# A change to a kernel

A Trainium2 kernel in raw Bass. Each change is traced through the code before it is run; then its result is given, and at the end why.

## The inputs

The reference program's inputs, by name, type and shape:

~~~text
L0_attn_X: float32 [4, 1024, 256]
L0_attn_Wq: float32 [256, 256]
L0_attn_Wk: float32 [256, 256]
L0_attn_Wv: float32 [256, 256]
L0_attn_Wo: float32 [256, 256]
L0_ffn_SU_ug: float32 [256]
L0_ffn_SU_dp: float32 [1024]
L0_ffn_Wscale_ug: float32 [2048]
L0_ffn_Wscale_dp: float32 [256]
L0_ffn_W_up: float32 [1024, 256]
L0_ffn_W_gate: float32 [1024, 256]
L0_ffn_W_down: float32 [256, 1024]
~~~

## The kernel

This version passes the check below. Parts that the changes do not touch are left out, as marked.

~~~python
import concourse.bass as bass
from concourse import mybir
from contextlib import ExitStack
F32 = mybir.dt.float32
F32R = mybir.dt.float32r
BF16 = mybir.dt.bfloat16
ALU = mybir.AluOpType
ACT = mybir.ActivationFunctionType
AX = mybir.AxisListType
P = 128
B, T, D, H, DH = 4, 1024, 256, 16, 16
INTER = 1024
SCALE = DH ** -0.5
EPS = 1e-5
CH = 512
NTOK = B * T
NCHUNK = NTOK // CH
TPC = CH // P
DC = D // P
IB = INTER // P
TB = T // P
HG = 4
NG = H // HG
NU = B * NG
NPAIR = HG // 2
SLOT = 64
NEG = -1.0e30
class Sem:
    def __init__(self, handle, ahead=0):
        self.handle, self.ahead = handle, ahead
    def wait(self, eng, count):
        eng.wait_ge(self.handle, count + self.ahead)
    def wait_apart(self, eng, count, passed):
        self.wait(eng, count)
        eng.sem_inc(passed.handle, 1)
    def by(self, ins, n=1):
        ins.then_inc(self.handle, n)
        return ins
    def give(self, eng):
        if self.ahead:
            eng.sem_inc(self.handle, self.ahead)
class Chain:
    def __init__(self, eng, handle):
        self.eng, self.handle, self.base, self.per, self.k, self.it = eng, handle, 0, 0, 0, 0
    def link(self, ins):
        ins.then_inc(self.handle, 1)
        self.k += 1
        self.eng.wait_ge(self.handle, self.it * self.per + (self.base + self.k))
    def link_apart(self, ins, passed):
        self.link(ins)
        self.eng.sem_inc(passed.handle, 1)
    def enter(self, it, per):
        self.it, self.per = it, per
        self.base += self.k
        self.k = 0
    def leave(self, iterations):
        assert self.k == self.per, (self.k, self.per)
        self.base += self.per * iterations
        self.it, self.per, self.k = 0, 0, 0
def ffn_block(nc, ps, io, scr):
    x_d = io["x"].rearrange("(c t p) d -> c p t d", t=TPC, p=P)
    ctx = ExitStack()
    with ctx:
        sb = lambda name, shape, dt=F32: ctx.enter_context(nc.sbuf_tensor(name, shape, dt))
        sem = lambda name, ahead=0: Sem(ctx.enter_context(nc.semaphore(name)), ahead)
# ... lines 66 to 89 left out
        NHB = 4
# ... lines 91 to 93 left out
        rsb = lambda name, shape, dt=F32: raw.enter_context(nc.sbuf_tensor(name, shape, dt))
# ... lines 95 to 122 left out
        passed = sem("passed")
        dve_chain = ctx.enter_context(nc.semaphore("dve_chain"))
        block = ctx.enter_context(nc.Block())
        def load_x(eng, c, par):
            eng.dma_start(x_sb[:, par], x_d[c]).then_inc(x_in[par].handle, 16)
        @block.sync
        def _(eng):
            for s in (*qkv_out, *y_out):
                s.give(eng)
            load_x(eng, 0, 0)
            load_x(eng, 1, 1)
            with eng.Fori(0, NCHUNK // 2) as it:
                for par in range(2):
                    c = it * 2 + par
                    xn_ok.wait_apart(eng, c + 1, passed)
                    load_x(eng, (c + 2) % NCHUNK, par)
                    rot_ok.wait_apart(eng, TPC * (c + 1), passed)
                    v_ok.wait_apart(eng, TPC * (c + 1), passed)
                    eng.dma_start(scr["qkv"][it, :, :, TPC * par:TPC * (par + 1), :].rearrange("g p t n -> p g t n"),
                                  qkv[par][:, :, :, :]).then_inc(qkv_out[par].handle, 16)
                    y_ok.wait_apart(eng, c + 1, passed)
                    eng.dma_start(scr["gate"][c].rearrange("o p n -> p o n"), y_sb[:, par]).then_inc(y_out[par].handle, 16)
            for par in range(2):
                qkv_out[par].wait(eng, 16 * NCHUNK // 2)
                y_out[par].wait(eng, 16 * NCHUNK // 2)
                x_in[par].wait(eng, 16 * (NCHUNK // 2 + 1))
        @block.gpsimd
        def _(eng):
            def rsqrt(n):
                var_ok.wait(eng, n)
                rstd_ok.by(eng.tensor_tensor(rstd[:, :], var_eps[:, :], minus_half[:, :], op=ALU.pow))
            rsqrt(1)
            with eng.Fori(0, NCHUNK) as c:
                rsqrt(c + 2)
        @block.tensor
        def _(pe):
            def transposes(n, par):
                xn_ok.wait(pe, n + 1)
                for d in range(DC):
                    for t in range(TPC):
                        last = pe.transpose(ps[:, 6 + d, t * P:(t + 1) * P], xn[:, t, d * P:(d + 1) * P], ident[:, :])
                xt_ok.by(last)
            def split_product(out, terms):
                for n, (lhs, rhs) in enumerate(terms):
                    last = pe.matmul(out, lhs, rhs, start=(n == 0), stop=(n == len(terms) - 1))
                return last
# ... lines 169 to 187 left out
            def down(c, ib):
# ... lines 189 to 194 left out
                for o in range(DC):
                    cols = slice(o * P, (o + 1) * P)
                    for k, (w, h) in enumerate(((wd_hi, hid_hi), (wd_hi, hid_lo), (wd_lo, hid_hi))):
                        last = pe.matmul(ps[:, 4 + o, :], w[:, ib, cols], h[:, r, :],
                                         start=(ib == 0 and k == 0), stop=(ib == IB - 1 and k == 2))
                down_ok.by(last)
            transposes(0, 0)
# ... lines 202 to 225 left out
        def _(act):
            v_ok.give(act)
            y_ok.give(act)
            def take_xh(n, par):
                xt_ok.wait(act, n + 1)
                xh_ok.by(act.copy(xh[par][:, :, :], ps[:, 6:8, :]))
            def take_v(c, par, t):
                qkv_ok.wait(act, TPC * c + t + 1)
                if t == 0:
                    qkv_out[par].wait(act, 8 * (c - par))
                v_ok.by(act.copy(qkv[par][:, :, t, 2 * HG * DH:],
                                 ps[:, 7, 0:D].rearrange("p (g n) -> p g n", g=NG)))
            take_xh(0, 0)
            with act.Fori(0, NCHUNK // 2) as it:
                for par in range(2):
                    c = it * 2 + par
                    for ib in range(IB):
                        n = IB * c + ib
                        gu_ok.wait(act, n + 1)
                        silu_ok.by(act.activation(silu[:, ib % 2, :], ps[:, 2 * (ib % 2) + 1, :], ACT.Silu,
                                                  scale=ws_ug[:, IB + ib:IB + ib + 1]))
                        hid_ok.wait(act, n + 1)
                        down_ok.wait(act, n - NHB + 1)
                        hh_ok.by(act.copy(hid_hi[:, ib % NHB, :], hid[:, ib % 2, :]))
                        if ib == 1:
                            take_v(c, par, 0)
                        if ib == 3:
                            take_v(c, par, 1)
                        if ib == 5:
                            take_xh(c + 1, 1 - par)
                    take_v(c, par, 2)
                    take_v(c, par, 3)
                    down_ok.wait(act, IB * (c + 1))
                    y_out[par].wait(act, 8 * (c - par))
                    for o in range(DC):
                        last = act.activation(y_sb[:, par, o, :], ps[:, 4 + o, :], ACT.Silu, scale=ws_dp[:, o:o + 1])
                    y_ok.by(last)
        @block.vector
        def _(dve):
# ... lines 265 to 269 left out
            def layernorm(n, par, nth):
                x_in[par].wait(dve, 16 * (nth + 1))
                for t in range(TPC):
                    last = dve.bn_stats(stats[:, t, :], x_sb[:, par, t, :])
                ch.link_apart(last, passed)
                for t in range(TPC):
                    last = dve.bn_aggr(moments[:, t, :], stats[:, t, :])
# ... lines 277 to 283 left out
            def take_xl(n, par):
                xt_ok.wait(dve, n + 1)
                xh_ok.wait(dve, n + 1)
                xl_ok.by(dve.tensor_tensor(xl[par][:, :, :], ps[:, 6:8, :], xh[par][:, :, :].bitcast(F32), op=ALU.subtract))
            def rotate(c, par, t):
# ... lines 289 to 303 left out
                for k in range(2):
                    half = slice(k * H, (k + 1) * H)
                    dst = qkv[par][:, :, t, k * HG * DH:(k + 1) * HG * DH]
                    last = dve.tensor_tensor(dst,
                                             rot_a[:, half, :].rearrange("p (g h) d -> p g (h d)", g=NG),
                                             rot_b[:, half, :].rearrange("p (g h) d -> p g (h d)", g=NG), op=ALU.add)
                rot_ok.by(last)
            layernorm(0, 0, 0)
# ... lines 312 to 337 left out
def prep_weights(nc, ps, io, sb, ident, had, cos, sin, su_ug, su_dp, ws_ug, ws_dp,
                 wqkv_hi, wqkv_lo, wug_hi, wug_lo, wd_hi, wd_lo, minus_half):
    ctx = ExitStack()
    with ctx:
        sem = lambda name: Sem(ctx.enter_context(nc.semaphore(name)))
# ... lines 343 to 355 left out
        NUG = DC * 2 * INTER // CH
        ND = IB * D // CH
        LOADS = 8
        block = ctx.enter_context(nc.Block())
        @block.sync
        def _(eng):
            eng.dma_start(wug[:, :, :], io["wug"].rearrange("(c p) n -> p c n", p=P)).then_inc(ug_in.handle, 16)
            eng.dma_start(wd[:, 0], io["wd"].rearrange("(c p) n -> p c n", p=P)).then_inc(d_in.handle, 16)
        @block.scalar
        def _(act):
            act.dma_start(wqkv[:, :, :], io["wqkv"].rearrange("(c p) n -> p c n", p=P)).then_inc(qkv_in.handle, 16)
            for dst, src in ((had, "had"), (cos, "cos"), (sin, "sin"), (su_ug, "su_ug"), (su_dp, "su_dp"),
                             (ws_ug, "ws_ug"), (ws_dp, "ws_dp")):
                full = tuple(slice(None) for _ in dst.shape)
                act.dma_start(dst[full], io[src]).then_inc(small_in.handle, 16)
            qkv_in.wait(act, 16)
            wq_hi.by(act.copy(wqkv_hi[:, :, :], wqkv[:, :, :]))
            scale_ok.wait(act, 2)
            for n in range(NUG + ND):
                prod.wait(act, n + 1)
                bank = ps[:, n % 8, :]
                if n < NUG:
                    o, cols = n // (NUG // DC), slice(n % (NUG // DC) * CH, (n % (NUG // DC) + 1) * CH)
                    last = act.mul(wug_hi[:, o, cols], bank, su_ug_s[:, o:o + 1])
                else:
                    for k in range(CH // D):
                        ib = (n - NUG) * (CH // D) + k
                        last = act.mul(wd_hi[:, ib, :], bank[:, k * D:(k + 1) * D], su_dp_s[:, ib:ib + 1])
                hi_ok.by(last)
        @block.gpsimd
        def _(eng):
            ones_ok.by(eng.memset(ident[:, :], 0.0))
            eng.memset(minus_half[:, :], -0.5)
            ones_ok.wait(eng, 1)
            ident_ok.by(eng.affine_select(out=ident[:, :], in_=ident[:, :], compare_op=ALU.not_equal, fill=1.0, base=0,
                                          pattern=[[-1, P]], channel_multiplier=1))
        @block.tensor
        def _(pe):
            small_in.wait(pe, 16 * 7)
            for n in range(NUG + ND):
                if n >= 8:
                    lo_ok.wait(pe, n - 7)
                if n < NUG:
                    o, k = n // (NUG // DC), n % (NUG // DC)
                    ug_fold.wait(pe, o + 1)
                    rhs = wug_f[:, o, k * CH:(k + 1) * CH]
                else:
                    d_fold.wait(pe, 3)
                    k = (n - NUG) * (CH // D)
                    rhs = wd[:, 1, k:k + CH // D, :]
                prod.by(pe.matmul(ps[:, n % 8, :], had[:, :], rhs, start=True, stop=True))
        @block.vector
        def _(dve):
            small_in.wait(dve, 16 * 7)
            scale_ok.by(dve.tensor_scalar_mul(su_ug_s[:, :], su_ug[:, :], float(D) ** -0.5))
            scale_ok.by(dve.tensor_scalar_mul(su_dp_s[:, :], su_dp[:, :], float(INTER) ** -0.5))
            ug_in.wait(dve, 16)
            for o, op in ((0, ALU.add), (1, ALU.subtract)):
                ug_fold.by(dve.tensor_tensor(wug_f[:, o, :], wug[:, 0, :], wug[:, 1, :], op=op))
            d_in.wait(dve, 16)
            for stage in range(3):
                step = 1 << stage
                if stage:
                    d_fold.wait(dve, stage)
                src, dst = (wd[:, i].rearrange("p (a two b) n -> p a two b n", two=2, b=step)
                            for i in (stage % 2, 1 - stage % 2))
                for o, op in ((0, ALU.add), (1, ALU.subtract)):
                    last = dve.tensor_tensor(dst[:, :, o], src[:, :, 0], src[:, :, 1], op=op)
                d_fold.by(last)
            wq_hi.wait(dve, 1)
            dve.tensor_tensor(wqkv_lo[:, :, :], wqkv[:, :, :], wqkv_hi[:, :, :].bitcast(F32), op=ALU.subtract)
            for n in range(NUG + ND):
                hi_ok.wait(dve, n + 1)
                bank = ps[:, n % 8, :]
                if n < NUG:
                    o, cols = n // (NUG // DC), slice(n % (NUG // DC) * CH, (n % (NUG // DC) + 1) * CH)
                    last = dve.scalar_tensor_tensor(wug_lo[:, o, cols], bank, su_ug_s[:, o:o + 1],
                                                    wug_hi[:, o, cols].bitcast(F32), ALU.mult, ALU.subtract)
                else:
                    for k in range(CH // D):
                        ib = (n - NUG) * (CH // D) + k
                        last = dve.scalar_tensor_tensor(wd_lo[:, ib, :], bank[:, k * D:(k + 1) * D],
                                                        su_dp_s[:, ib:ib + 1], wd_hi[:, ib, :].bitcast(F32),
                                                        ALU.mult, ALU.subtract)
                lo_ok.by(last)
def attention_block(nc, ps, io, scr):
    QC = T // CH
    STEPS = [(c, j) for c in range(QC) for j in range(TPC * (c + 1))]
    NS = len(STEPS)
    LAG = 2
    RING = 3
    first = lambda c, j: max(0, P * j - CH * c)
    diagonal = lambda c, j: P * j >= CH * c
    TILES = []
    for i in range(TB):
        for part in range(i // TPC + 1):
            w = min(P * (i + 1) - CH * part, CH)
            TILES += [(i, part, w, hs) for hs in (((0, 2), (1, 3)) if 2 * w <= CH else ((0,), (1,), (2,), (3,)))]
    NT = len(TILES)
    A_TILES = sum(i < TPC for i, _, _, _ in TILES)
    assert NT % 2 == 0
    PER_STEP = [0, 4, 4, 4, 4, 4, 4, 4, 4, 3, 3, 1]
    BY_DVE = (1, 5)
    by_act = lambda v, tb: (TB - len(BY_DVE)) * v + sum(x not in BY_DVE for x in range(tb + 1))
    by_dve = lambda v, tb: len(BY_DVE) * v + sum(x in BY_DVE for x in range(tb + 1))
    T_BANK = (5, 6, 7, 5, 6, 7, 5, 6)
    PIECE = [sum(PER_STEP[:s]) for s in range(NS + 1)]
    ctx = ExitStack()
    with ctx:
        sb = lambda name, shape, dt=F32: ctx.enter_context(nc.sbuf_tensor(name, shape, dt))
        sem = lambda name, ahead=0: Sem(ctx.enter_context(nc.semaphore(name)), ahead)
        ident = sb("a_ident", [P, P])
        ident_b = sb("a_ident_b", [P, P], BF16)
        ident_r = sb("a_ident_r", [P, P], F32R)
        mask = sb("a_mask", [P, P], BF16)
        loaded = sb("loaded", [P, TB, 3 * HG * DH])
        slots = sb("slots", [P, TB, 2 * HG, SLOT], F32R)
        qk_t = [sb(f"qk_t{i}", [P, 2 * NPAIR, T], F32R) for i in range(2)]
        v_ones = [sb(f"v_ones{i}", [P, TB, HG, 2 * DH]) for i in range(2)]
        probs = sb("probs", [P, RING, NPAIR, 2, CH])
        maxes = sb("maxes", [P, QC, TB, HG])
        maxes_b = sb("maxes_b", [P, TPC, HG])
        shift = [sb(f"shift{c}", [TPC * HG, P], F32R) for c in range(QC)]
        o_raw = [sb(f"o_raw{c}", [P, CH]) for c in range(QC)]
        o_inv = sb("o_inv", [P, QC, TPC, HG])
        o_nat = [sb(f"o_nat{c}", [P, TPC, HG * DH]) for c in range(QC)]
        passed = sem("a_passed")
        consts = sem("a_consts")
        loaded_ok = sem("loaded_ok")
        hi_ok, lo_ok = sem("slots_hi"), sem("slots_lo")
        v_ok = sem("v_ones_ok")
        t_ok = sem("t_ok")
        t_act, t_dve = sem("t_act", 1), sem("t_dve", 1)
        tile_ok, tile_read = sem("tile_ok"), sem("tile_read", 2)
        maxb_ok = sem("maxb_ok")
        mt_ok, mt_read = sem("mt_ok"), sem("mt_read")
        row_in = [sem(f"row_in{c}", 64) for c in range(QC)]
        st_ok, exp_ok = sem("st_ok"), sem("exp_ok", 2)
        sel_ok = sem("sel_ok")
# ... lines 495 to 499 left out
        S_BANK, PV_BANK, MAX_BANK, X_BANK = 0, 4, 5, 7
        NDIAG = sum(diagonal(*s) for s in STEPS)
        block = ctx.enter_context(nc.Block())
        def units(eng, slot):
            with eng.Fori(0, NU // 2 - 1) as it:
                for par in range(2):
                    slot(it * 2 + par, par, True, True, it)
            slot(NU - 2, 0, True, False, NU // 2 - 1)
            slot(NU - 1, 1, False, False, NU // 2 - 1)
        @block.sync
        def _(eng):
            for s in (*row_in, *o_out):
                s.give(eng)
            def load(v, b, g):
                if not isinstance(v, int) or v > 0:
                    hi_ok.wait(eng, v)
                    lo_ok.wait(eng, v)
                    v_ok.wait_apart(eng, v, passed)
                loaded_ok.by(eng.dma_start(loaded[:, :, :], scr["qkv"][b, g]), 16)
            def rows(v, par, c):
                mt_read.wait(eng, QC * v + c + 1)
                for h in range(HG):
                    row = SLOT * (h % 2) + 2 * DH
                    row_in[c].by(eng.dma_start(qk_t[par][row:row + 1, h // 2, c * CH:(c + 1) * CH].bitcast(F32),
                                               shift[c][h:h + HG * (TPC - 1) + 1:HG, :].bitcast(F32)), 16)
            def store(u, c, b, g):
                o_ok.wait_apart(eng, QC * u + c + 1, passed)
                dst = scr["heads"][b * QC + c, :, :, g, :]
                o_out[c].by(eng.dma_start(dst, o_nat[c][:, :, :]), 16)
            load(0, 0, 0)
            load(1, 0, 1)
            rows(0, 0, 0)
            def slot(u, par, nxt, nxt2, it):
                b = it // 2 if isinstance(it, int) else it // 2
                g = (it % 2) * 2 + par
                rows(u, par, 1)
                if nxt2:
                    load(u + 2, (it + 1) // 2, ((it + 1) % 2) * 2 + par)
                if nxt:
                    rows(u + 1, 1 - par, 0)
                store(u, 0, b, g)
                store(u, 1, b, g)
            units(eng, slot)
            for c in range(QC):
                o_out[c].wait(eng, 16 * NU)
        @block.gpsimd
        def _(eng):
            consts.by(eng.memset(ident[:, :], 0.0))
            consts.by(eng.memset(mask[:, :], 0.0))
            for i in range(2):
                eng.memset(v_ones[i][:, :, :, DH:], 1.0)
            consts.by(eng.memset(slots[:, :, :, 2 * DH:3 * DH].bitcast(F32), 0.0))
            consts.wait(eng, 3)
            consts.by(eng.affine_select(out=ident[:, :], in_=ident[:, :], compare_op=ALU.not_equal, fill=1.0, base=0,
                                        pattern=[[-1, P]], channel_multiplier=1))
            consts.by(eng.affine_select(out=mask[:, :], in_=mask[:, :], compare_op=ALU.is_ge, fill=NEG, base=0,
                                        pattern=[[-1, P]], channel_multiplier=1))
            consts.by(eng.memset(slots[:, :, HG:, 2 * DH:2 * DH + 1].bitcast(F32), 1.0))
            consts.wait(eng, 6)
            eng.tensor_copy(ident_r[:, :], ident[:, :])
            consts.by(eng.tensor_copy(ident_b[:, :], ident[:, :]))
            def make_hi(v):
                loaded_ok.wait(eng, 16 * (v + 1))
                if not isinstance(v, int) or v > 0:
                    t_ok.wait_apart(eng, TB * v, passed)
                qk = loaded[:, :, 0:2 * HG * DH].rearrange("p t (h d) -> p t h d", d=DH)
                eng.tensor_copy(slots[:, :, :, 0:DH], qk)
                eng.tensor_copy(slots[:, :, 0:HG, DH:2 * DH], qk[:, :, 0:HG, :])
                hi_ok.by(eng.tensor_copy(slots[:, :, HG:, 3 * DH:], qk[:, :, HG:, :]))
            def take_v(v, par):
                src = loaded[:, :, 2 * HG * DH:].rearrange("p t (h d) -> p t h d", d=DH)
                v_ok.by(eng.tensor_copy(v_ones[par][:, :, :, 0:DH], src))
            make_hi(0)
            take_v(0, 0)
            make_hi(1)
            def slot(u, par, nxt, nxt2, it):
                for s, (c, j) in enumerate(STEPS):
                    if diagonal(c, j):
                        for p in range(NPAIR):
                            exp_ok.wait_apart(eng, NPAIR * (NS * u + s) + p + 1, passed)
                            r = (NS * par + s) % RING
                            v = probs[:, r, p, :, 0:P]
                            sel_ok.by(eng.affine_select(out=v, in_=v, compare_op=ALU.is_ge, fill=0.0, base=0,
                                                        pattern=[[0, 2], [1, P]], channel_multiplier=-1))
                    if s == TPC - 1:
                        if nxt:
                            take_v(u + 1, 1 - par)
                        if nxt2:
                            make_hi(u + 2)
            units(eng, slot)
        @block.tensor
        def _(pe):
            free = {bank: [] for bank in (MAX_BANK, MAX_BANK + 1, X_BANK)}
            def claim(bank, reader):
                for s, n in free[bank]:
                    s.wait(pe, n)
                free[bank] = [reader]
            def to_rows(v, tb):
                claim(T_BANK[tb], (t_dve, by_dve(v, tb)) if tb in BY_DVE else (t_act, by_act(v, tb)))
                if tb == 0:
                    hi_ok.wait(pe, v + 1)
                    lo_ok.wait(pe, v + 1)
                for x in range(2 * NPAIR):
                    last = pe.transpose(ps[:, T_BANK[tb], x * P:(x + 1) * P].bitcast(F32R),
                                        slots[:, tb, 2 * x:2 * x + 2, :].rearrange("p a b -> p (a b)"), ident_r[:, :])
                t_ok.by(last)
            def max_tile(v, par, k):
                i, part, w, heads = TILES[k]
                if k == 0 or TILES[k - 1][0] < i:
                    t_act.wait(pe, by_act(v, i))
                    t_dve.wait(pe, by_dve(v, i))
                bank = MAX_BANK + k % 2
                claim(bank, (tile_read, NT * v + k + 1))
                for n, h in enumerate(heads):
                    rows = slice(SLOT * (h % 2), SLOT * (h % 2 + 1))
                    masked = part == i // TPC
                    last = pe.matmul(ps[:, bank, n * w:(n + 1) * w], qk_t[par][rows, h // 2, i * P:(i + 1) * P],
                                     qk_t[par][rows, NPAIR + h // 2, part * CH:part * CH + w],
                                     start=True, stop=not masked)
                    if masked:
                        last = pe.matmul(ps[:, bank, (n + 1) * w - P:(n + 1) * w], ident_b[:, :], mask[:, :],
                                         start=False, stop=True)
                tile_ok.by(last)
            def max_rows(v, c):
                claim(X_BANK, (mt_read, QC * v + c + 1))
                if c == 0:
                    tile_read.wait(pe, NT * v + A_TILES)
                    m = maxes[:, 0, 0:TPC, :]
                else:
                    maxb_ok.wait(pe, v + 1)
                    m = maxes_b[:, :, :]
                mt_ok.by(pe.transpose(ps[0:TPC * HG, X_BANK, 0:P], m.rearrange("p a b -> p (a b)"), ident[:, :]))
            def scores(u, par, s, p):
                c, j = STEPS[s]
                exp_ok.wait(pe, NPAIR * (NS * u + s - 1) + p + 1)
                if j == 0 and p == 0:
                    row_in[c].wait(pe, 16 * HG * (u + 1))
                q0 = CH * c + first(c, j)
                for e in range(2):
                    rows = slice(SLOT * e, SLOT * (e + 1))
                    last = pe.matmul(ps[:, S_BANK + 2 * p + e, 0:CH - first(c, j)],
                                     qk_t[par][rows, NPAIR + p, j * P:(j + 1) * P],
                                     qk_t[par][rows, p, q0:(c + 1) * CH], start=True, stop=True)
                st_ok.by(last)
            def weigh(u, par, s):
                c, j = STEPS[s]
                exp_ok.wait(pe, NPAIR * (NS * u + s + 1))
                if diagonal(c, j):
                    d = sum(diagonal(*x) for x in STEPS[:s + 1])
                    sel_ok.wait(pe, NPAIR * (NDIAG * u + d))
                if s == 0:
                    v_ok.wait(pe, u + 1)
                if j == 0:
                    o_read.wait(pe, QC * u + c)
                r = (NS * par + s) % RING
                for h in range(HG):
                    last = pe.matmul(ps[2 * DH * h:2 * DH * (h + 1), PV_BANK, first(c, j):CH], v_ones[par][:, j, h, :],
                                     probs[:, r, h // 2, h % 2, 0:CH - first(c, j)],
                                     start=(j == 0), stop=(j == TPC * (c + 1) - 1))
                pv_ok.by(last)
            def to_tokens(u, c):
                claim(X_BANK, (o_ok, QC * u + c + 1))
                o_read.wait(pe, QC * u + c + 1)
                for t in range(TPC):
                    last = pe.transpose(ps[:, X_BANK, t * P:(t + 1) * P], o_raw[c][:, t * P:(t + 1) * P], ident[:, :])
                ot_ok.by(last)
            consts.wait(pe, 7)
            for tb in range(TB):
                to_rows(0, tb)
            for k in range(NT):
                max_tile(0, 0, k)
                if k == A_TILES + 3:
                    max_rows(0, 0)
            def slot(u, par, nxt, nxt2, it):
                v, vpar = u + 1, 1 - par
                for bank in (MAX_BANK, MAX_BANK + 1):
                    free[bank] = [(tile_read, NT * (u + 1))]
                free[X_BANK] = [(o_ok, QC * u), (mt_read, QC * u + 1)]
                for s in range(NS):
                    tiles = list(range(PIECE[s], PIECE[s + 1])) if nxt else []
                    if nxt and s == 0:
                        for tb in (0, 1, 2):
                            to_rows(v, tb)
                    scores(u, par, s, 0)
                    for k in tiles[:2]:
                        max_tile(v, vpar, k)
                    scores(u, par, s, 1)
                    if nxt and s == 0:
                        for tb in (3, 4, 5):
                            to_rows(v, tb)
                    if nxt and s == 1:
                        for tb in (6, 7):
                            to_rows(v, tb)
                    if s == 1:
                        max_rows(u, 1)
                    for k in tiles[2:3]:
                        max_tile(v, vpar, k)
                    if s >= LAG:
                        weigh(u, par, s - LAG)
                    for k in tiles[3:]:
                        max_tile(v, vpar, k)
                    if nxt and s == 5:
                        max_rows(v, 0)
                    if s == 7:
                        to_tokens(u, 0)
                for s in range(NS - LAG, NS):
                    weigh(u, par, s)
                if nxt:
                    for k in range(PIECE[NS], NT):
                        max_tile(v, vpar, k)
                to_tokens(u, 1)
            units(pe, slot)
        @block.scalar
        def _(act):
            exp_ok.give(act)
            o_read.give(act)
            t_act.give(act)
            def take_rows(v, par, tb):
                t_ok.wait(act, TB * v + tb + 1)
                t_act.by(act.copy(qk_t[par][:, :, tb * P:(tb + 1) * P],
                                  ps[:, T_BANK[tb], :].rearrange("p (x n) -> p x n", x=2 * NPAIR)))
            def take_max(v, c):
                mt_ok.wait(act, QC * v + c + 1)
                row_in[c].wait(act, 16 * HG * v)
                mt_read.by(act.mul(shift[c][:, :], ps[0:TPC * HG, X_BANK, 0:P], -1.0))
            def exponentials(u, par, s, p):
                c, j = STEPS[s]
                w = CH - first(c, j)
                st_ok.wait(act, NPAIR * (NS * u + s) + p + 1)
                pv_ok.wait(act, NS * u + s - RING + 1)
                bank = S_BANK + 2 * p
                exp_ok.by(act.activation(probs[:, (NS * par + s) % RING, p, :, 0:w], ps[:, bank:bank + 2, 0:w],
                                         ACT.Exp, scale=SCALE))
            def take_o(u, c):
                pv_ok.wait(act, NS * u + (TPC if c == 0 else NS))
                o_read.by(act.copy(o_raw[c][:, :], ps[:, PV_BANK, :]))
            for tb in range(TB):
                if tb not in BY_DVE:
                    take_rows(0, 0, tb)
            take_max(0, 0)
            def slot(u, par, nxt, nxt2, it):
                v, vpar = u + 1, 1 - par
                for s in range(NS):
                    if nxt and s == 0:
                        for tb in (0, 2):
                            take_rows(v, vpar, tb)
                    exponentials(u, par, s, 0)
                    exponentials(u, par, s, 1)
                    if nxt and s == 0:
                        for tb in (3, 4):
                            take_rows(v, vpar, tb)
                    if nxt and s == 1:
                        for tb in (6, 7):
                            take_rows(v, vpar, tb)
                    if s == 1:
                        take_max(u, 1)
                    if nxt and s == 5:
                        take_max(v, 0)
                    if s == 5:
                        take_o(u, 0)
                take_o(u, 1)
            units(act, slot)
        @block.vector
        def _(dve):
            for s in (tile_read, pv_ok, t_dve, o_ok):
                s.give(dve)
            def make_lo(v):
                hi_ok.wait(dve, v + 1)
                qk = loaded[:, :, 0:2 * HG * DH].rearrange("p t (h d) -> p t h d", d=DH)
                dve.tensor_tensor(slots[:, :, 0:HG, 3 * DH:], qk[:, :, 0:HG, :], slots[:, :, 0:HG, 0:DH].bitcast(F32),
                                  op=ALU.subtract)
                lo_ok.by(dve.tensor_tensor(slots[:, :, HG:, DH:2 * DH], qk[:, :, HG:, :],
                                           slots[:, :, HG:, 0:DH].bitcast(F32), op=ALU.subtract))
            def take_rows(v, par, tb):
                t_ok.wait(dve, TB * v + tb + 1)
                t_dve.by(dve.tensor_copy(qk_t[par][:, :, tb * P:(tb + 1) * P],
                                         ps[:, T_BANK[tb], :].rearrange("p (x n) -> p x n", x=2 * NPAIR)))
            def read_tile(v, k):
                i, part, w, heads = TILES[k]
                tile_ok.wait(dve, NT * v + k + 1)
                n = len(heads)
                tile_read.by(dve.tensor_reduce(maxes[:, part, i, heads[0]:heads[-1] + 1:2],
                                               ps[:, MAX_BANK + k % 2, 0:n * w].rearrange("p (h k) -> p h k", h=n),
                                               axis=AX.X, op=ALU.max))
            def both_parts(v):
                tile_read.wait(dve, NT * (v + 1))
                maxb_ok.by(dve.tensor_tensor(maxes_b[:, :, :], maxes[:, 0, TPC:, :], maxes[:, 1, TPC:, :], op=ALU.max))
            def normalise(u, c):
                ot_ok.wait(dve, QC * u + c + 1)
                rows = ps[:, X_BANK, :].rearrange("p (t h d) -> p t h d", t=TPC, d=2 * DH)
                inv = o_inv[:, c]
                inv_ok.by(dve.reciprocal(inv, rows[:, :, :, DH]))
                inv_ok.wait(dve, QC * u + c + 1)
                o_out[c].wait(dve, 16 * u)
                o_ok.by(dve.tensor_tensor(o_nat[c][:, :, :].rearrange("p t (h d) -> p t h d", d=DH), rows[:, :, :, 0:DH],
                                          inv.rearrange("p t (h one) -> p t h one", one=1)
                                          .to_broadcast([P, TPC, HG, DH]), op=ALU.mult))
            make_lo(0)
            for tb in BY_DVE:
                take_rows(0, 0, tb)
            for k in range(NT):
                read_tile(0, k)
            both_parts(0)
            make_lo(1)
            def slot(u, par, nxt, nxt2, it):
                v = u + 1
                for s in range(NS):
                    if nxt and s == 0:
                        for tb in BY_DVE:
                            take_rows(v, 1 - par, tb)
                    if nxt:
                        for k in range(PIECE[s], PIECE[s + 1]):
                            read_tile(v, k)
                    if s == 7:
                        normalise(u, 0)
                    if nxt2 and s == 9:
                        make_lo(v + 1)
                if nxt:
                    for k in range(PIECE[NS], NT):
                        read_tile(v, k)
                    both_parts(v)
                normalise(u, 1)
            units(dve, slot)
def output_block(nc, ps, io, scr):
# ... lines 824 to 826 left out
    with ctx:
        sb = lambda name, shape, dt=F32: ctx.enter_context(nc.sbuf_tensor(name, shape, dt))
        sem = lambda name, ahead=0: Sem(ctx.enter_context(nc.semaphore(name)), ahead)
# ... lines 830 to 832 left out
        wo_lo = sb("wo_lo", [P, DC, D], F32R)
        heads = [sb(f"heads{i}", [P, TPC, D]) for i in range(2)]
        gate = [sb(f"gate{i}", [P, DC, CH]) for i in range(2)]
        xt = [sb(f"xt{i}", [P, DC, CH]) for i in range(2)]
# ... lines 837 to 839 left out
        res = [sb(f"res{i}", [P, DC, CH]) for i in range(2)]
        passed = sem("o_passed")
        consts, wo_in, wo_ok = sem("o_consts"), sem("wo_in"), sem("wo_ok")
        heads_in = [sem(f"heads_in{i}") for i in range(2)]
        more_in = [sem(f"more_in{i}") for i in range(2)]
        t_ok, hi_ok, lo_ok = sem("o_t_ok"), sem("o_hi_ok", 2), sem("o_lo_ok", 2)
        s_ok = sem("s_ok")
        gated = sem("gated", 1)
# ... lines 848 to 851 left out
        def _(eng):
            for s in res_out:
                s.give(eng)
            eng.dma_start(wo[:, :, :], io["wo"].rearrange("(c p) n -> p c n", p=P)).then_inc(wo_in.handle, 16)
            def load(c, par):
                heads_in[par].by(eng.dma_start(heads[par][:, :, :], scr["heads"][c].rearrange("p t g n -> p t (g n)")), 16)
                more_in[par].by(eng.dma_start(gate[par][:, :, :], scr["gate"][c].rearrange("o p n -> p o n")), 16)
                more_in[par].by(eng.dma_start(xt[par][:, :, :], xt_d[c]), 16)
            load(0, 0)
            load(1, 1)
            with eng.Fori(0, NCHUNK // 2) as it:
                for par in range(2):
                    c = it * 2 + par
                    res_ok.wait_apart(eng, c + 1, passed)
                    res_out[par].by(eng.dma_start(out_d[c], res[par][:, :, :]), 16)
                    load((c + 2) % NCHUNK, par)
            for par in range(2):
                res_out[par].wait(eng, 16 * NCHUNK // 2)
                heads_in[par].wait(eng, 16 * (NCHUNK // 2 + 1))
                more_in[par].wait(eng, 32 * (NCHUNK // 2 + 1))
        @block.gpsimd
        def _(eng):
            consts.by(eng.memset(ident[:, :], 0.0))
            consts.wait(eng, 1)
            consts.by(eng.affine_select(out=ident[:, :], in_=ident[:, :], compare_op=ALU.not_equal, fill=1.0, base=0,
                                        pattern=[[-1, P]], channel_multiplier=1))
        @block.tensor
        def _(pe):
            consts.wait(pe, 2)
            wo_ok.wait(pe, 2)
            with pe.Fori(0, NCHUNK // 2) as it:
                for par in range(2):
                    c = it * 2 + par
                    heads_in[par].wait(pe, 16 * (it + 1))
                    hi_ok.wait(pe, c - 1)
                    lo_ok.wait(pe, c - 1)
                    for d in range(DC):
                        for t in range(TPC):
                            last = pe.transpose(ps[:, 2 * par + d, t * P:(t + 1) * P],
                                                heads[par][:, t, d * P:(d + 1) * P], ident[:, :])
                    t_ok.by(last)
                    hi_ok.wait(pe, c + 1)
                    lo_ok.wait(pe, c + 1)
                    gated.wait(pe, c)
                    for o in range(DC):
                        cols = slice(o * P, (o + 1) * P)
                        terms = [(w[:, d, cols], a[:, d, :]) for d in range(DC)
                                 for w, a in ((wo_hi, o_hi[par]), (wo_hi, o_lo[par]), (wo_lo, o_hi[par]))]
                        for n, (w, a) in enumerate(terms):
                            last = pe.matmul(ps[:, 4 + o, :], w, a, start=(n == 0), stop=(n == len(terms) - 1))
                    s_ok.by(last)
        @block.scalar
        def _(act):
            hi_ok.give(act)
            wo_in.wait(act, 16)
            wo_ok.by(act.copy(wo_hi[:, :, :], wo[:, :, :]))
            with act.Fori(0, NCHUNK // 2) as it:
                for par in range(2):
                    t_ok.wait(act, it * 2 + par + 1)
                    hi_ok.by(act.copy(o_hi[par][:, :, :], ps[:, 2 * par:2 * par + 2, :]))
        @block.vector
        def _(dve):
            for s in (lo_ok, gated, res_ok):
                s.give(dve)
            wo_ok.wait(dve, 1)
            wo_ok.by(dve.tensor_tensor(wo_lo[:, :, :], wo[:, :, :], wo_hi[:, :, :].bitcast(F32), op=ALU.subtract))
            with dve.Fori(0, NCHUNK // 2) as it:
                for par in range(2):
                    c = it * 2 + par
                    hi_ok.wait(dve, c + 1)
                    lo_ok.by(dve.tensor_tensor(o_lo[par][:, :, :], ps[:, 2 * par:2 * par + 2, :],
                                               o_hi[par][:, :, :].bitcast(F32), op=ALU.subtract))
                    s_ok.wait(dve, c + 1)
                    more_in[par].wait(dve, 32 * (it + 1))
                    gated.by(dve.tensor_tensor(prod[:, :, :], ps[:, 4:6, :], gate[par][:, :, :], op=ALU.mult))
                    gated.wait(dve, c + 1)
                    res_out[par].wait(dve, 16 * it)
                    res_ok.by(dve.tensor_tensor(res[par][:, :, :], prod[:, :, :], xt[par][:, :, :], op=ALU.add))
def build(nc, io):
    scr = {
        "qkv": nc.dram_tensor("scr_qkv", (B, NG, P, TB, 3 * HG * DH), F32).ap(),
        "gate": nc.dram_tensor("scr_gate", (NCHUNK, DC, P, CH), F32).ap(),
        "heads": nc.dram_tensor("scr_heads", (NCHUNK, P, TPC, NG, HG * DH), F32).ap(),
    }
    with nc.psum_tensor("ps", [P, 8, CH], F32) as ps:
        ffn_block(nc, ps, io, scr)
        attention_block(nc, ps, io, scr)
        output_block(nc, ps, io, scr)
def kernel(L0_attn_X, L0_attn_Wq, L0_attn_Wk, L0_attn_Wv, L0_attn_Wo, L0_ffn_SU_ug, L0_ffn_SU_dp,
# ... lines 941 to 943 left out
    from concourse.bass_utils import run_bass_kernel_spmd
    lay = lambda a: np.ascontiguousarray(np.asarray(a))
    columns = lambda v: lay(np.asarray(v).reshape(-1, P).T)
    x = lay(L0_attn_X).reshape(NTOK, D)
    had = np.ones((1, 1), np.float32)
# ... lines 949 to 953 left out
    sin = np.stack([-np.sin(angles), np.sin(angles)], axis=-1).reshape(T, DH).astype(np.float32)
    tokens = lambda a: lay(a.reshape(TB, P, DH).transpose(1, 0, 2))
    arrays = {
        "x": x,
# ... lines 958 to 971 left out
    io = {n: nc.dram_tensor("in_" + n, a.shape, mybir.dt.from_np(a.dtype), kind="ExternalInput").ap()
          for n, a in arrays.items()}
    io["out"] = nc.dram_tensor("out_t", (D, NTOK), F32, kind="ExternalOutput").ap()
# ... lines 975 to 978 left out
~~~

## The check

Each version is built for the chip and then run in the instruction-level simulator with its race detector on. The run must end, and the outputs must be finite and agree with the reference within bounds. A version can fail by a data race, a semaphore race, a deadlock, NaN or inf, wrong values, a read of memory that it has not written, or a refusal by the build. The simulator fills memory that was never written with NaN and refuses most reads of bytes that still belong to an earlier tile.

## Change 1, to the kernel above

~~~diff
--- before.py
+++ after.py
@@ -450,15 +450,14 @@
     for i in range(TB):
         for part in range(i // TPC + 1):
             w = min(P * (i + 1) - CH * part, CH)
-            TILES += [(i, part, w, hs) for hs in (((0, 2), (1, 3)) if 2 * w <= CH else ((0,), (1,), (2,), (3,)))]
+            n = max(k for k in (1, 2, 4) if k * w <= CH)
+            TILES += [(i, part, w, range(h, h + n)) for h in range(0, HG, n)]
     NT = len(TILES)
     A_TILES = sum(i < TPC for i, _, _, _ in TILES)
     assert NT % 2 == 0
-    PER_STEP = [0, 4, 4, 4, 4, 4, 4, 4, 4, 3, 3, 1]
-    BY_DVE = (1, 5)
-    by_act = lambda v, tb: (TB - len(BY_DVE)) * v + sum(x not in BY_DVE for x in range(tb + 1))
-    by_dve = lambda v, tb: len(BY_DVE) * v + sum(x in BY_DVE for x in range(tb + 1))
-    T_BANK = (5, 6, 7, 5, 6, 7, 5, 6)
+    PER_STEP = [0, 3, 4, 4, 4, 4, 4, 4, 4, 3, 2, 1]
+    FILLS = TB // 2
+    FILL_BANK = [5 + n % 3 for n in range(2 * FILLS)]
     PIECE = [sum(PER_STEP[:s]) for s in range(NS + 1)]
     ctx = ExitStack()
     with ctx:
@@ -470,7 +469,8 @@
         mask = sb("a_mask", [P, P], BF16)
         loaded = sb("loaded", [P, TB, 3 * HG * DH])
         slots = sb("slots", [P, TB, 2 * HG, SLOT], F32R)
-        qk_t = [sb(f"qk_t{i}", [P, 2 * NPAIR, T], F32R) for i in range(2)]
+        k_t = [sb(f"k_t{i}", [P, NPAIR, T], F32R) for i in range(2)]
+        q_t = [sb(f"q_t{i}", [P, 2, NPAIR, T], F32R) for i in range(2)]
         v_ones = [sb(f"v_ones{i}", [P, TB, HG, 2 * DH]) for i in range(2)]
         probs = sb("probs", [P, RING, NPAIR, 2, CH])
         maxes = sb("maxes", [P, QC, TB, HG])
@@ -481,6 +481,7 @@
         o_nat = [sb(f"o_nat{c}", [P, TPC, HG * DH]) for c in range(QC)]
         passed = sem("a_passed")
         consts = sem("a_consts")
+        zeros_ok = sem("zeros_ok")
         loaded_ok = sem("loaded_ok")
         hi_ok, lo_ok = sem("slots_hi"), sem("slots_lo")
         v_ok = sem("v_ones_ok")
@@ -520,7 +521,7 @@
                 mt_read.wait(eng, QC * v + c + 1)
                 for h in range(HG):
                     row = SLOT * (h % 2) + 2 * DH
-                    row_in[c].by(eng.dma_start(qk_t[par][row:row + 1, h // 2, c * CH:(c + 1) * CH].bitcast(F32),
+                    row_in[c].by(eng.dma_start(q_t[par][row:row + 1, h % 2, h // 2, c * CH:(c + 1) * CH].bitcast(F32),
                                                shift[c][h:h + HG * (TPC - 1) + 1:HG, :].bitcast(F32)), 16)
             def store(u, c, b, g):
                 o_ok.wait_apart(eng, QC * u + c + 1, passed)
@@ -561,7 +562,7 @@
             def make_hi(v):
                 loaded_ok.wait(eng, 16 * (v + 1))
                 if not isinstance(v, int) or v > 0:
-                    t_ok.wait_apart(eng, TB * v, passed)
+                    t_ok.wait_apart(eng, 2 * FILLS * v, passed)
                 qk = loaded[:, :, 0:2 * HG * DH].rearrange("p t (h d) -> p t h d", d=DH)
                 eng.tensor_copy(slots[:, :, :, 0:DH], qk)
                 eng.tensor_copy(slots[:, :, 0:HG, DH:2 * DH], qk[:, :, 0:HG, :])
@@ -594,28 +595,29 @@
                 for s, n in free[bank]:
                     s.wait(pe, n)
                 free[bank] = [reader]
-            def to_rows(v, tb):
-                claim(T_BANK[tb], (t_dve, by_dve(v, tb)) if tb in BY_DVE else (t_act, by_act(v, tb)))
-                if tb == 0:
+            def to_rows(v, n):
+                f, of_k = n // 2, n % 2
+                bank = FILL_BANK[n]
+                claim(bank, (t_dve if of_k else t_act, FILLS * v + f + 1))
+                if n == 0:
                     hi_ok.wait(pe, v + 1)
                     lo_ok.wait(pe, v + 1)
-                for x in range(2 * NPAIR):
-                    last = pe.transpose(ps[:, T_BANK[tb], x * P:(x + 1) * P].bitcast(F32R),
-                                        slots[:, tb, 2 * x:2 * x + 2, :].rearrange("p a b -> p (a b)"), ident_r[:, :])
+                for p in range(NPAIR):
+                    for t in range(2):
+                        pair = slots[:, 2 * f + t, HG * of_k + 2 * p:HG * of_k + 2 * p + 2, :]
+                        last = pe.transpose(ps[:, bank, (2 * p + t) * P:(2 * p + t + 1) * P].bitcast(F32R),
+                                            pair.rearrange("p a b -> p (a b)"), ident_r[:, :])
                 t_ok.by(last)
             def max_tile(v, par, k):
                 i, part, w, heads = TILES[k]
-                if k == 0 or TILES[k - 1][0] < i:
-                    t_act.wait(pe, by_act(v, i))
-                    t_dve.wait(pe, by_dve(v, i))
+                if k == 0:
+                    t_dve.wait(pe, FILLS * v + 1)
                 bank = MAX_BANK + k % 2
                 claim(bank, (tile_read, NT * v + k + 1))
                 for n, h in enumerate(heads):
-                    rows = slice(SLOT * (h % 2), SLOT * (h % 2 + 1))
                     masked = part == i // TPC
-                    last = pe.matmul(ps[:, bank, n * w:(n + 1) * w], qk_t[par][rows, h // 2, i * P:(i + 1) * P],
-                                     qk_t[par][rows, NPAIR + h // 2, part * CH:part * CH + w],
-                                     start=True, stop=not masked)
+                    last = pe.matmul(ps[:, bank, n * w:(n + 1) * w], q_t[par][:, h % 2, h // 2, i * P:(i + 1) * P],
+                                     k_t[par][:, h // 2, part * CH:part * CH + w], start=True, stop=not masked)
                     if masked:
                         last = pe.matmul(ps[:, bank, (n + 1) * w - P:(n + 1) * w], ident_b[:, :], mask[:, :],
                                          start=False, stop=True)
@@ -636,10 +638,9 @@
                     row_in[c].wait(pe, 16 * HG * (u + 1))
                 q0 = CH * c + first(c, j)
                 for e in range(2):
-                    rows = slice(SLOT * e, SLOT * (e + 1))
                     last = pe.matmul(ps[:, S_BANK + 2 * p + e, 0:CH - first(c, j)],
-                                     qk_t[par][rows, NPAIR + p, j * P:(j + 1) * P],
-                                     qk_t[par][rows, p, q0:(c + 1) * CH], start=True, stop=True)
+                                     k_t[par][:, p, j * P:(j + 1) * P],
+                                     q_t[par][:, e, p, q0:(c + 1) * CH], start=True, stop=True)
                 st_ok.by(last)
             def weigh(u, par, s):
                 c, j = STEPS[s]
@@ -664,8 +665,9 @@
                     last = pe.transpose(ps[:, X_BANK, t * P:(t + 1) * P], o_raw[c][:, t * P:(t + 1) * P], ident[:, :])
                 ot_ok.by(last)
             consts.wait(pe, 7)
-            for tb in range(TB):
-                to_rows(0, tb)
+            zeros_ok.wait(pe, 1)
+            for n in range(2 * FILLS):
+                to_rows(0, n)
             for k in range(NT):
                 max_tile(0, 0, k)
                 if k == A_TILES + 3:
@@ -678,18 +680,18 @@
                 for s in range(NS):
                     tiles = list(range(PIECE[s], PIECE[s + 1])) if nxt else []
                     if nxt and s == 0:
-                        for tb in (0, 1, 2):
-                            to_rows(v, tb)
+                        for n in (0, 1, 2):
+                            to_rows(v, n)
+                    if nxt and s == 1:
+                        for n in (6, 7):
+                            to_rows(v, n)
                     scores(u, par, s, 0)
                     for k in tiles[:2]:
                         max_tile(v, vpar, k)
                     scores(u, par, s, 1)
                     if nxt and s == 0:
-                        for tb in (3, 4, 5):
-                            to_rows(v, tb)
-                    if nxt and s == 1:
-                        for tb in (6, 7):
-                            to_rows(v, tb)
+                        for n in (3, 4, 5):
+                            to_rows(v, n)
                     if s == 1:
                         max_rows(u, 1)
                     for k in tiles[2:3]:
@@ -714,10 +716,13 @@
             exp_ok.give(act)
             o_read.give(act)
             t_act.give(act)
-            def take_rows(v, par, tb):
-                t_ok.wait(act, TB * v + tb + 1)
-                t_act.by(act.copy(qk_t[par][:, :, tb * P:(tb + 1) * P],
-                                  ps[:, T_BANK[tb], :].rearrange("p (x n) -> p x n", x=2 * NPAIR)))
+            def take_q(v, par, f):
+                t_ok.wait(act, 2 * FILLS * v + 2 * f + 1)
+                for e in range(2):
+                    half = slice(SLOT * e, SLOT * (e + 1))
+                    last = act.copy(q_t[par][half, e, :, 2 * f * P:2 * (f + 1) * P],
+                                    ps[half, FILL_BANK[2 * f], :].rearrange("p (x n) -> p x n", x=NPAIR))
+                t_act.by(last)
             def take_max(v, c):
                 mt_ok.wait(act, QC * v + c + 1)
                 row_in[c].wait(act, 16 * HG * v)
@@ -733,24 +738,21 @@
             def take_o(u, c):
                 pv_ok.wait(act, NS * u + (TPC if c == 0 else NS))
                 o_read.by(act.copy(o_raw[c][:, :], ps[:, PV_BANK, :]))
-            for tb in range(TB):
-                if tb not in BY_DVE:
-                    take_rows(0, 0, tb)
+            for f in range(FILLS):
+                take_q(0, 0, f)
             take_max(0, 0)
             def slot(u, par, nxt, nxt2, it):
                 v, vpar = u + 1, 1 - par
                 for s in range(NS):
                     if nxt and s == 0:
-                        for tb in (0, 2):
-                            take_rows(v, vpar, tb)
+                        take_q(v, vpar, 0)
+                    if nxt and s == 1:
+                        take_q(v, vpar, 3)
                     exponentials(u, par, s, 0)
                     exponentials(u, par, s, 1)
                     if nxt and s == 0:
-                        for tb in (3, 4):
-                            take_rows(v, vpar, tb)
-                    if nxt and s == 1:
-                        for tb in (6, 7):
-                            take_rows(v, vpar, tb)
+                        take_q(v, vpar, 1)
+                        take_q(v, vpar, 2)
                     if s == 1:
                         take_max(u, 1)
                     if nxt and s == 5:
@@ -763,6 +765,10 @@
         def _(dve):
             for s in (tile_read, pv_ok, t_dve, o_ok):
                 s.give(dve)
+            for i in range(2):
+                for e in range(2):
+                    last = dve.memset(q_t[i][SLOT * (1 - e):SLOT * (2 - e), e].bitcast(F32), 0.0)
+            zeros_ok.by(last)
             def make_lo(v):
                 hi_ok.wait(dve, v + 1)
                 qk = loaded[:, :, 0:2 * HG * DH].rearrange("p t (h d) -> p t h d", d=DH)
@@ -770,15 +776,15 @@
                                   op=ALU.subtract)
                 lo_ok.by(dve.tensor_tensor(slots[:, :, HG:, DH:2 * DH], qk[:, :, HG:, :],
                                            slots[:, :, HG:, 0:DH].bitcast(F32), op=ALU.subtract))
-            def take_rows(v, par, tb):
-                t_ok.wait(dve, TB * v + tb + 1)
-                t_dve.by(dve.tensor_copy(qk_t[par][:, :, tb * P:(tb + 1) * P],
-                                         ps[:, T_BANK[tb], :].rearrange("p (x n) -> p x n", x=2 * NPAIR)))
+            def take_k(v, par, f):
+                t_ok.wait(dve, 2 * FILLS * v + 2 * f + 2)
+                t_dve.by(dve.tensor_copy(k_t[par][:, :, 2 * f * P:2 * (f + 1) * P],
+                                         ps[:, FILL_BANK[2 * f + 1], :].rearrange("p (x n) -> p x n", x=NPAIR)))
             def read_tile(v, k):
                 i, part, w, heads = TILES[k]
                 tile_ok.wait(dve, NT * v + k + 1)
                 n = len(heads)
-                tile_read.by(dve.tensor_reduce(maxes[:, part, i, heads[0]:heads[-1] + 1:2],
+                tile_read.by(dve.tensor_reduce(maxes[:, part, i, heads[0]:heads[-1] + 1],
                                                ps[:, MAX_BANK + k % 2, 0:n * w].rearrange("p (h k) -> p h k", h=n),
                                                axis=AX.X, op=ALU.max))
             def both_parts(v):
@@ -795,8 +801,8 @@
                                           inv.rearrange("p t (h one) -> p t h one", one=1)
                                           .to_broadcast([P, TPC, HG, DH]), op=ALU.mult))
             make_lo(0)
-            for tb in BY_DVE:
-                take_rows(0, 0, tb)
+            for f in range(FILLS):
+                take_k(0, 0, f)
             for k in range(NT):
                 read_tile(0, k)
             both_parts(0)
@@ -805,8 +811,8 @@
                 v = u + 1
                 for s in range(NS):
                     if nxt and s == 0:
-                        for tb in BY_DVE:
-                            take_rows(v, 1 - par, tb)
+                        for f in range(FILLS):
+                            take_k(v, 1 - par, f)
                     if nxt:
                         for k in range(PIECE[s], PIECE[s + 1]):
                             read_tile(v, k)
~~~

### Trace

1. The hunks, in order.
   - TILES: the head grouping becomes consecutive `range(h, h + n)`. `PER_STEP` is changed. `BY_DVE`, `by_act`, `by_dve` and `T_BANK` give way to `FILLS`, `FILL_BANK`.
   - Buffers: `qk_t` is replaced by `k_t` and `q_t` (a plane per head parity). The semaphore `zeros_ok` is new.
   - Sync: `rows` writes into `q_t`. Pool: `make_hi` counts `2 * FILLS * v`.
   - PE: `to_rows`, `max_tile`, `scores`, the prologue and the slot order change. The per-tile waits on `t_act`/`t_dve` go.
   - ACT: `take_q` replaces `take_rows`. DVE: four memsets, `take_k`, and the `read_tile` slice.

2. Tile counts. With `n = max(k ... k * w <= CH)`: i=0 has w=128 and 1 tile; i=1 has w=256 and 2; i=2 and i=3 have 4 each. So A_TILES = 11. Then i=4 gives 4+1, i=5 gives 4+2, i=6 gives 4+4, i=7 gives 4+4, which is 27. NT = 38 and the evenness assert holds. `PER_STEP` sums to 0+3+28+3+2+1 = 37, and one tail tile is run by `range(PIECE[NS], NT)` on both PE and DVE. `max_rows(v, 0)` at s=5 comes after PIECE[6] = 19 tiles, beyond 11; the prologue issues it at k=14. The counts agree on every engine.

3. Layout. `to_rows` puts pair p, token block t at column `(2 * p + t) * P`. The bank viewed as `"p (x n)"`, x=2, is therefore [pair, 256 tokens], matching the destination columns `2 * f * P:2 * (f + 1) * P`. FILLS = 4 and 4·256 = 1024, all of T. Pair p stacks head 2p on rows 0–63 and head 2p+1 on 64–127. `take_q` copies rows half e into plane e, so head h sits in `q_t[par][:, h % 2, h // 2]`. The other half must be zero for the 128-row product to be one head only.

4. Who writes those zero halves? `dve.memset(q_t[i][SLOT * (1 - e):SLOT * (2 - e), e]...)`: plane 0 gets rows 64–127, plane 1 gets rows 0–63, for both i. `take_q` writes only the complementary halves, and the row DMA writes row 32 in plane 0 and row 96 in plane 1, again complementary. No later write touches the zeros. The memsets run on one engine, in order, with the increment on the last; `zeros_ok.wait(pe, 1)` precedes every PE read. The Trainium skill (the Vector engine page) warns that same-engine order alone does not make a dependent read safe, but these four outputs are disjoint and no DVE instruction reads them. The k rows facing the zeros are finite, coming from `slots`, whose rows 32–47 Pool zeroes (row 32 of k is set to 1) and whose remainder is filled by hi and lo.

5. The removed waits are the sharpest suspicion: can `max_tile` read a column of `q_t` or `k_t` before it is filled? Banks of n=0..7 are 5,6,7,5,6,7,5,6; even n is read by ACT, odd n by DVE. For a unit v (base 4v):
   - n=3 claims bank 5, waits t_act 1.
   - n=4 claims bank 6, waits t_dve 1.
   - n=5 claims bank 7, waits t_act 2.
   - n=6 claims bank 5, waits t_dve 2.
   - n=7 claims bank 6, waits t_act 3.
   - Tile 0 claims bank 5, whose reader is n=6's: t_act 4. It also waits t_dve 1 explicitly.
   - Tile 1 claims bank 6, whose reader is n=7's: t_dve 4.

   Tile 0 is i=0 and needs q fill 0 and k fill 0: satisfied. From tile 1 on, all four q fills and all four k fills are complete. `free[bank] = [reader]` plus `s.wait(pe, n)` supplies what the removed lines did. Unit v's tiles start at s=1 (PER_STEP[0] = 0), after n=6 and 7 are issued in that same s=1.

6. Scores of unit u follow all its tiles in PE order, so the same waits cover them, and `row_in[c].wait` covers the shift row.

7. Overwrites. `take_q(v)` and `take_k(v)` write buffers last read by unit u-1's scores. Both wait on t_ok from transposes issued after those matmuls; matmuls complete in program order by the Trainium skill's TensorE page. The row DMAs of unit u-1 completed before its scores, through `row_in`. Could the row DMA for c=0 of unit v collide with max tiles still running? It writes q columns 0–511, after `mt_read`, which follows tile_read of all 11 tiles with i<4; remaining tiles read q columns from 512. `k_t` is not written by it. For c=1, `maxb_ok` follows every tile. These orders hold.

8. PSUM collisions. n=0 and n=1 wait tile_read `NT * (u + 1)`; n=2 waits `o_ok` and `mt_read`. `max_rows(u, 1)` claims bank 7 with n=5's reader, t_dve 3. In slots without `nxt` the initial `free` stays. ACT reads bank 5 in two halves and increments after the second copy. Each rewrite waits for its reader.

9. Accumulation bits. Four heads in one bank at w=128: each head's `start=True` clears the bank's bits, then its mask matmul adds onto just-set columns. Head 1's clear comes after head 0's group is finished, and data is not cleared. For i=1, two heads at w=256 fill 512 columns exactly.

10. Deadlock. In slot u, s=0: PE issues n=0,1,2, scores p=0,1, then 3,4,5; ACT does take_q 0, two exponentials, take_q 1 and 2; DVE does take_k 0 to 3. n=3 needs take_q 0; n=5 needs take_q 1, which follows exponentials fed by scores already issued. n=4 needs take_k 0 from n=1. At s=1, n=6 needs take_k 1 (n=3), n=7 needs take_q 2 (n=4). ACT's take_q 3 waits n=6, issued before scores of s=1, so the exponentials behind it get their input. DVE's take_k 3 waits n=7; nothing PE needs before n=7 lies behind it on DVE. Tile 0 at s=1 waits t_act 4, given before exponentials(1). In the prologue, ACT and DVE consume in fill order. No cycle forms.

11. Counts and operands. `take_q` waits 8v+2f+1 and `take_k` 8v+2f+2, matching n=2f and 2f+1. `make_hi` waits 8v, as before. `t_act` and `t_dve` each have one incrementing engine besides the same engine's give. The changed compute operands start at partition 0 or 64; PSUM reads are fp32; bitcasts keep 4 bytes. `maxes[..., heads[0]:heads[-1] + 1]` has n entries in head order.

12. Space: 32 KiB of `qk_t` becomes 16 + 32 KiB per partition. With slots 16, probs 24, v_ones 8, loaded 6 and the small ones, the block is near 111 KiB, well below 208.

13. Weighing: no fault survived. The riskiest access is `max_tile` reading `q_t`/`k_t` without per-tile waits; it is closed by `claim(bank, (tile_read, NT * v + k + 1))`, which for tiles 0 and 1 waits the last fill readers. The forecast is a pass, with residual risk in builder checks on the memsets of FP32R halves.

Verdict before the run: it passes the check (chance of passing: 88 in 100).

### Result

The version passed the check.

## Why change 1 passed

A near version deadlocked:

~~~text
DeadlockException: Deadlock detected!
simulate(): machine quiescent with 16 timeline(s) still parked — deadlock:
  Core 0: PE waits for DVE, DVE waits for PE.
  The program has branches, so an instruction said to be still to come may never run.
  Core 0: PE is stuck at I-2260 (Matmult, kernel.py:608): tile_read (Sem150) is 40 and must be >= 41. DVE I-4598 (TensorReduce, kernel.py:787) would add 1, but comes 2 instructions after I-4592, where DVE is stuck; 113 more instructions would add to it.
  Core 0: DVE is stuck at I-4592 (TensorCopy, kernel.py:781): t_ok (Sem146) is 14 and must be >= 16. PE I-2170 (Matmult, kernel.py:608) adds 1 on each pass of its loop, and P
~~~

From that version to this one:

~~~diff
--- before.py
+++ after.py
@@ -683,4 +683,7 @@
                         for n in (0, 1, 2):
                             to_rows(v, n)
+                    if nxt and s == 1:
+                        for n in (6, 7):
+                            to_rows(v, n)
                     scores(u, par, s, 0)
                     for k in tiles[:2]:
@@ -689,7 +692,4 @@
                     if nxt and s == 0:
                         for n in (3, 4, 5):
-                            to_rows(v, n)
-                    if nxt and s == 1:
-                        for n in (6, 7):
                             to_rows(v, n)
                     if s == 1:
@@ -747,4 +747,6 @@
                     if nxt and s == 0:
                         take_q(v, vpar, 0)
+                    if nxt and s == 1:
+                        take_q(v, vpar, 3)
                     exponentials(u, par, s, 0)
                     exponentials(u, par, s, 1)
@@ -752,6 +754,4 @@
                         take_q(v, vpar, 1)
                         take_q(v, vpar, 2)
-                    if nxt and s == 1:
-                        take_q(v, vpar, 3)
                     if s == 1:
                         take_max(u, 1)
~~~

The riskiest place is PE's order at s=1 against DVE's. DVE issues all four `take_k(v, 1 - par, f)` at s=0, ahead of every `read_tile`. So nothing PE issues before n=7 may need a `read_tile` of unit v. Now `for n in (6, 7): to_rows(v, n)` stands ahead of `scores(u, par, s, 0)` and of `tiles[:2]`; n=6 claims bank 5 from n=3's reader (t_dve 2) and n=7 claims bank 6 from n=4's (t_act 3).

The near version issued tiles 0 and 1 first. Then n=6 claimed bank 5 from tile 0: tile_read 38+0+1, plus 2 ahead, is 41, the count PE lacks. DVE waits for t_ok 16, n=7 of v=1, and has 14 (8+6). The message names this pair.

The ACT move is needed too: tile 0 now claims bank 5 from n=6's reader, t_act 4, that is `take_q(v, vpar, 3)`. Behind the exponentials of s=1 it would wait for `scores(u, par, s, 1)`, which PE issues after tile 0 (not run).

The earlier kernel also issued tb 6 and 7 after two tiles, but `BY_DVE = (1, 5)` left DVE only blocks filled at s=0. The rule comes from the code: in-order queues and `claim`.

On a chip. No chip run of this version is shown, and a pass in the simulator leaves that open.

The trace in hindsight. Step 10 decided it, with "nothing PE needs before n=7 lies behind it on DVE" and t_act 4 "given before exponentials(1)"; these are the two orders that the near version lacked. Step 5's claim table supports it. Step 8 leans on `o_ok`, whose definition is left out. The pass settles the closing doubt about builder checks on the memsets of F32R halves.

To carry over. When PSUM fills shift between reader engines, list for each bank claim which reader PE waits for, and check that this reader's queue is not already parked on a later fill from PE.
